# A change to a kernel

A Trainium2 kernel in Tile for eight cores. Each change is traced through the code before it is run; then its result is given, and at the end why.

## The inputs

From the reference program:

~~~python
kernel_name = 'mk_decoder_postln_d1_seqx_r4_aa685f'
~~~

The reference program's inputs, by name, type and shape, before any split over the cores:

~~~text
x: bfloat16 [8, 256, 512]
ctx_2048: bfloat16 [8, 256, 512]
mask_Bx1x2048_fk1: bfloat16 [8, 1, 512]
L0_attn_Wq: bfloat16 [512, 512]
L0_attn_Wk: bfloat16 [512, 512]
L0_attn_Wv: bfloat16 [512, 512]
L0_attn_Wu: bfloat16 [512, 512]
L0_attn_Wo: bfloat16 [512, 512]
L0_xattn_Wq: bfloat16 [256, 256]
L0_xattn_bq: bfloat16 [256]
L0_xattn_Wk: bfloat16 [256, 256]
L0_xattn_bk: bfloat16 [256]
L0_xattn_Wv: bfloat16 [256, 256]
L0_xattn_bv: bfloat16 [256]
L0_ffn_router_weight: bfloat16 [16, 512]
L0_ffn_router_bias: bfloat16 [16]
L0_ffn_gate_up_proj: bfloat16 [16, 512, 1024]
L0_ffn_gate_up_proj_bias: bfloat16 [16, 1024]
L0_ffn_down_proj: bfloat16 [16, 512, 512]
L0_ffn_down_proj_bias: bfloat16 [16, 512]
~~~

## The kernel

This version passes the check below. Parts that the changes do not touch are left out, as marked.

~~~python
from contextlib import ExitStack
import numpy as np
import ml_dtypes
import concourse.bass as bass
from concourse import mybir
from concourse.libnrt import PhysicalAddress, get_dma_mask_from_physical
from concourse.replica_groups import logical_to_physical_core_id
BF = mybir.dt.bfloat16
I32 = mybir.dt.int32
F32 = mybir.dt.float32
ACT = mybir.ActivationFunctionType
ALU = mybir.AluOpType
AX = mybir.AxisListType
# ... lines 14 to 24 left out
def routes(arm, r):
    base = arm.logical - arm.logical % 8
    src = arm.pa.phys
# ... lines 28 to 32 left out
def const_table():
    p = np.arange(128)
    ident = np.eye(128)
    blk = (p[:, None] // 32 == p[None, :] // 32) / 32.0
    o = np.arange(128)
    seln = []
# ... lines 39 to 42 left out
    e4 = (p[:, None] == 32 * np.arange(4)[None, :] + 16) * 1.0
    um = (p[:, None] < p[None, :]) * 1.0
    iota = np.broadcast_to(p[None, :], (128, 128))
    tb = np.tile(np.arange(4), 8)
    vals = np.stack([np.broadcast_to(p[:, None], (128, 32)), np.broadcast_to(tb[None, :] + 1, (128, 32)), np.zeros((128, 32))], axis=2)
    return np.concatenate([ident, blk, *seln, e4, um, iota, vals.reshape(128, 96)], axis=1).astype(ml_dtypes.bfloat16)
def kernel(tc, ins, outs):
# ... lines 50 to 52 left out
    V, A, G, T, S = nc.vector, nc.scalar, nc.gpsimd, nc.tensor, nc.sync
    with tc.sbuf_pool(name="w", bufs=1) as W:
        def tile(shape, dt=BF, name=None):
            return W.tile(shape, dt, name=name)
# ... lines 57 to 61 left out
        A.dma_start(out=ct[:, 0:256], in_=table[:, 0:256])
        ident = ct[:, 0:128]
        blk = ct[:, 128:256]
        seln = [ct[:, 256:384], ct[:, 384:512]]
        e4 = ct[:, 512:516]
        um = ct[:, 516:644]
        iota = ct[:, 644:772]
# ... lines 69 to 88 left out
        G.dma_start(out=smp[:], in_=ins["mask_Bx1x2048_fk1"][0, 0, :].rearrange("(c p) -> p c", p=128))
        tmb = tile([128, 512], name="tmb")
        G.dma_start(out=tmb[:], in_=ins["mask_Bx1x2048_fk1"][0, 0, :].partition_broadcast(128))
        rw = tile([16, 512], name="rw")
        G.dma_start(out=rw[:], in_=ins["L0_ffn_router_weight"][:, :])
        rb = tile([1, 16], name="rb")
        G.dma_start(out=rb[:], in_=ins["L0_ffn_router_bias"][:].unsqueeze(0))
        gub = tile([4, 1024], name="gub")
        G.dma_start(out=gub[:], in_=ins["L0_ffn_gate_up_proj_bias"][:, :])
        db = tile([16, 512], name="db")
        G.dma_start(out=db[:], in_=ins["L0_ffn_down_proj_bias"][:, :])
# ... lines 100 to 104 left out
        warm = tile([128, 512], name="warm")
# ... lines 106 to 116 left out
        vaug = tile([128, 4, 16, 32], name="vaug")
# ... lines 118 to 126 left out
        onesq = tile([128, 128], name="onesq")
        G.memset(onesq[:], 1.0)
        onef = tile([128, 1], F32, name="onef")
# ... lines 130 to 133 left out
        vals = ct[:, 772:868].rearrange("p (i v) -> p i v", v=3)
# ... lines 135 to 137 left out
        gvm = gub[:].rearrange("e (d m t) -> e m t d", m=4, t=2)
        bq = tile([128, 4, 2, 4], F32, name="bq")
        rwT = tile([128, 4, 16], name="rwT")
        pf = tile([128, 1], F32, name="pf")
        dump = tile([128, 8], F32, name="dump")
        x1b = tile([128, 2, 512], name="x1b")
        ksb = tile([128, 4, 512], name="ksb")
        qsb = tile([128, 4, 512], name="qsb")
        bqk = tile([128, 8], F32, name="bqk")
        smf = tile([128, 4], F32, name="smf")
        def layernorm(pool, src, out, tag):
            st = pool.tile([128, 6], F32, name="st" + tag)
            V.bn_stats(st[:], src)
            mv = pool.tile([128, 2], F32, name="mv" + tag)
            V.bn_aggr(mv[:], st[:])
            rs = pool.tile([128, 1], F32, name="rs" + tag)
            G.tensor_scalar(rs[:], mv[:, 1:2], 1e-5, None, ALU.add)
            G.tensor_tensor(rs[:], rs[:], mhalf[:], ALU.pow)
            yield
            V.tensor_scalar(out, src, mv[:, 0:1], rs[:], ALU.subtract, ALU.mult)
        def run(*gens):
            gens = list(gens)
            while gens:
                for g in list(gens):
                    if next(g, "end") == "end":
                        gens.remove(g)
        order = ExitStack()
        order.enter_context(tc.manual_schedule(engines={mybir.EngineType.PE, mybir.EngineType.DVE, mybir.EngineType.Activation}))
        with tc.sbuf_pool(name="pa", bufs=1) as PA, tc.psum_pool(name="psa", bufs=1) as PS:
            def tr(name):
                return PS.tile([128, 1024], BF, name=name, tag="tr", bufs=2)
            def mm(name):
                return PS.tile([128, 512], F32, name=name, tag="mm", bufs=6)
# ... lines 171 to 215 left out
            pb = mm("pb")
# ... lines 217 to 265 left out
            def kproj(g):
# ... lines 267 to 269 left out
                A.activation(ksb[:, g], p[:], ACT.Identity, bias=bqk[:, 4 + g:5 + g])
            def vproj(c):
                p = mm("pv")
# ... lines 273 to 275 left out
                V.tensor_scalar(vaug[:, c, :, :16], p[:, :256].rearrange("p (h d) -> p h d", h=16), smf[:, c:c + 1], None, ALU.mult)
            def ytrans(a):
                pt = tr("pyT")
                for k in range(4):
                    T.transpose(pt[:, k * 128:(k + 1) * 128], y[:, a, k::4], ident)
                if a == 0:
                    A.activation(yT[:, :, a * 128:(a + 1) * 128], pt[:, :512].rearrange("p (k t) -> p k t", k=4), ACT.Copy)
                else:
                    V.tensor_copy(yT[:, :, a * 128:(a + 1) * 128], pt[:, :512].rearrange("p (k t) -> p k t", k=4))
            def oproj(a):
                p = mm("pz")
                T.matmul(p[:], lhsT=ident, rhs=xs[:, a], start=True, stop=False)
# ... lines 288 to 290 left out
            def vones(c):
                V.tensor_copy(vaug[:, c, :, 16:17], smp[:, c:c + 1].unsqueeze(1).to_broadcast([128, 16, 1]))
            wtrans("k")
            wtrans("v")
            A.activation(dead[:], eps[:], ACT.Exp)
# ... lines 296 to 300 left out
            ln0 = layernorm(PA, pz0[:], x1b[:, 0], "a0")
            kproj(1)
            pz1 = oproj(1)
            next(ln0)
            ln1 = layernorm(PA, pz1[:], x1b[:, 1], "a1")
            next(ln1)
            vproj(0)
            next(ln0, 0)
# ... lines 309 to 313 left out
            next(ln1, 0)
            vproj(2)
            for g in range(4):
                p = mm("pqg")
                for a in range(2):
                    T.matmul(p[:], lhsT=waug["q"][:, a, 4 * g:4 * g + 4, :].rearrange("p h d -> p (h d)"), rhs=x1b[:, a, :], start=(a == 0), stop=(a == 1))
                if g % 2 == 0:
                    V.tensor_scalar(qsb[:, g], p[:], bqk[:, g:g + 1], None, ALU.add)
                else:
                    A.activation(qsb[:, g], p[:], ACT.Identity, bias=bqk[:, g:g + 1])
# ... lines 324 to 327 left out
        early.close()
        late = ExitStack()
        WL = late.enter_context(tc.sbuf_pool(name="wl", bufs=1))
        def tile(shape, dt=BF, name=None):
            return WL.tile(shape, dt, name=name)
        x2b = tile([128, 2, 512], name="x2b")
# ... lines 334 to 348 left out
        posi = pair([128, 16], I32, "posi")
        ri = pair([128, 16], I32, "ri")
        rf = pair([128, 16], F32, "rf")
        nrf = pair([128, 16], F32, "nrf")
        ci = pair([128, 16], I32, "ci")
        cb = pair([128, 16], BF, "cb")
        hot = pair([128, 16, 128], BF, "hot")
        sqh = tile([128, 6, 128], F32, name="sqh")
# ... lines 357 to 361 left out
        idg = pair([128, 8], I32, "idg")
        ids = pair([128, 8], I32, "ids")
# ... lines 364 to 366 left out
        ctn = pair([1, 1], I32, "ctn")
        zo = pair([128, 512], BF, "zo")
        zp = pair([128, 3, 512], BF, "zp")
        yo = pair([128, 512], BF, "yo")
        yall = pair([128, 8, 512], BF, "yall")
        cc_ = ExitStack()
        cc = cc_.enter_context(tc.collective(replica_groups=GROUPS, shared_outs=[xd[0][:, :], xd[1][:, :], sp[:], zp[0][:], zp[1][:], yall[0][:], yall[1][:]], sems=12))
        sx, ss, sz, sy = (cc.sems[i:i + 2] for i in (0, 2, 4, 6))
        sl, zl, yl, sq_ = cc.sems[8:12]
        passed = cc.remote_sem_update_broadcast(sq_).ins
        bank = {}
        def fin(name, shape, dt=F32):
            return bank["pool"].tile(shape, dt, name=name, tag="fin", bufs=1)
        def router(a):
            p = fin("pxT2", [128, 512], BF)
            for k in range(4):
                T.transpose(p[:, k * 128:(k + 1) * 128], x2b[:, a, k::4], ident)
            V.tensor_copy(xT2[:, a], p[:].rearrange("p (k t) -> p k t", k=4))
            yield
            pl = fin("pl", [128, 16])
            T.matmul(pl[:], lhsT=ones[:, :128], rhs=rb[:], start=True, stop=False)
            for k in range(4):
                T.matmul(pl[:], lhsT=xT2[:, a, k, :], rhs=rwT[:, k, :], start=False, stop=(k == 3))
            V.tensor_copy(lgx[:, a, :16], pl[:])
            V.max(t8[:, a], lgx[:, a, :16])
            V.tensor_scalar(nm[:, a:a + 1], t8[:, a, 0:1], -1.0, None, ALU.mult)
            A.activation(ee[:, a], lgx[:, a, :16], ACT.Exp, bias=nm[:, a:a + 1])
            if a:
                A.activation(dead1[:], ee[:, 1, 0:1], ACT.Silu)
            V.memset(t8[:, a, 4:8], -3e38)
            V.match_replace(mr[:, a], t8[:, a], lgx[:, a], 3e38)
            yield
            V.scalar_tensor_tensor(em[:, a], mr[:, a, :16], 1e38, ee[:, a], ALU.is_ge, ALU.mult, accum_out=sm[:, a:a + 1])
            V.reciprocal(rsm[:, a:a + 1], sm[:, a:a + 1])
            V.tensor_scalar(sc[:, a], em[:, a], rsm[:, a:a + 1], None, ALU.mult)
            G.tensor_copy(scb_[:, a], sc[:, a])
            V.tensor_copy(mysc[:, a, :, 0], sc[:, a, bass.ds(mine, 4)])
        def exchange(a):
            S.dma_start(out=xd[a][0:128, :], in_=x2b[:, a])
            for arm in tc.SwitchCoreId([mybir.EngineType.Pool]):
                rts = [routes(arm, (arm.logical % 8) ^ x) for x in (1, 2, 3)]
                assert all(n == 16 for _, n in rts)
                for x in (1, 2, 3):
                    cc.remote_dma(sp[:, a, x - 1], sc[:, a], remote_sem=ss[a], local_sem=sl, **rts[x - 1][0])
                for x in (1, 2, 3):
                    cc.remote_dma(xd[a][128 * x:128 * x + 128, :], x2b[:, a], remote_sem=sx[a], local_sem=sl, **rts[x - 1][0])
                cc.wait_inc(sl, 96, acquire_for_writing=[x2b[:, a], sc[:, a]])
            cc.wait_inc(ss[a], 48, acquire=[sp[:, a]])
            cc.wait_inc(sx[a], 48, acquire=[xd[a][:, :]])
            if a == 0:
                cc.wait_inc(sq_, passed.remote_sem_inc(), acquire=[xd[0][:, :]])
        def spread(a, c0):
            V.tensor_tensor(cho[a][:], iota[:, c0:c0 + 2].unsqueeze(1).to_broadcast([128, 16, 2]), cb[a][:].unsqueeze(2).to_broadcast([128, 16, 2]), ALU.is_equal)
            V.tensor_scalar(rhs[a][:, :, 0, :], cho[a][:], pf[:], None, ALU.mult)
            V.tensor_tensor(rhs[a][:, :, 1:3, :], cho[a][:].unsqueeze(2).to_broadcast([128, 16, 2, 2]), vals[:, 16 * a:16 * a + 16, 1:3].unsqueeze(3).to_broadcast([128, 16, 2, 2]), ALU.mult)
        def collect(a, lo, hi):
            n = hi - lo
            pl = fin("plist", [128, n, 3, 2])
            for i in range(4 * lo, 4 * hi):
                T.matmul(pl[:, i // 4 - lo], lhsT=hot[a][:, i, :], rhs=rhs[a][:, i], start=(i % 4 == 0), stop=(i % 4 == 3))
            l, t, e = ls[a][:, lo:hi], lt[a][:, lo:hi], le[a][:, lo:hi]
            V.tensor_copy(l, pl[:])
            def slots(t):
                return t[:, 2 * lo:2 * hi].rearrange("p (e h) -> p e h", h=2)
            V.scalar_tensor_tensor(t, l[:, :, 1, :], 128.0, l[:, :, 0, :], ALU.mult, ALU.add)
            V.tensor_scalar(slots(idg[a]), t, -128.0, 0.0, ALU.add, ALU.max)
            V.tensor_scalar(e, l[:, :, 1, :], 0.0, None, ALU.is_equal)
            V.tensor_tensor(e, e, slots(dump), ALU.mult)
            V.scalar_tensor_tensor(slots(ids[a]), t, -128.0, e, ALU.add, ALU.add)
            V.tensor_scalar(slots(ssc[a]), l[:, :, 2, :], 1.0 / 1.702, None, ALU.mult)
        def lists(a):
            V.tensor_copy(mysc[:, a, :, 1:4].rearrange("p e t -> p t e"), sp[:, a, :, bass.ds(mine, 4)])
            flat = mysc[:, a].rearrange("p e t -> p (e t)")
            V.tensor_scalar(mk[a][:], flat, 0.0, None, ALU.is_gt)
            pp = fin("ppre", [128, 2, 16])
            m4 = mk[a][:].rearrange("p (e t) -> p e t", t=4)
            p4 = pp[:, 0].rearrange("p (e t) -> p e t", t=4)
            T.matmul(pp[:, 0], lhsT=um, rhs=mk[a][:], start=True, stop=False)
            for n in (1, 2, 3):
                T.matmul(p4[:, :, n:4], lhsT=onesq[:], rhs=m4[:, :, 0:4 - n], start=False, stop=(n == 3))
            T.matmul(pp[:, 1], lhsT=onesq[:], rhs=mk[a][:], start=True, stop=True)
            V.tensor_scalar(off[a][:], mk[a][:], 8192.0, -8192.0, ALU.mult, ALU.add)
            V.tensor_tensor(posi[a][:], pp[:, 0], off[a][:], ALU.add)
            V.tensor_reduce(cnt[a][:], pp[:, 1].rearrange("p (e t) -> p e t", t=4), AX.X, ALU.add)
            V.tensor_scalar(ri[a][:], posi[a][:], 127, None, ALU.bitwise_and)
            V.tensor_scalar(ci[a][:], posi[a][:], 7, None, ALU.arith_shift_right)
            V.tensor_copy(rf[a][:], ri[a][:])
            V.tensor_copy(cb[a][:], ci[a][:])
            V.tensor_copy(vals[:, 16 * a:16 * a + 16, 2], flat)
            V.tensor_reduce(cmx[a][:], cnt[a][0:1, :], AX.X, ALU.max)
            V.tensor_copy(ctn[a][:], cmx[a][:])
# ... lines 458 to 479 stand in the diff
                G.indirect_dma_start(out=xg[:, h], out_offset=None, in_=xd[a][:, :], in_offset=bass.IndirectOffsetOnAxis(ap=cols[h], axis=0))
            return xg
        def cols(t, b):
# ... lines 483 to 662 stand in the diff
        PEE = [mybir.EngineType.PE]
        wgv = wgu[:].rearrange("p e k (d m t) -> p e k m t d", m=4, t=2)
        def block(a, xg, ev, scol, bcol, wcol):
            if isinstance(ev, int):
                def wg(k, m, t):
                    return wgv[:, ev, k, m, t, :]
                def wd(m):
                    return wdn[:, ev, m, :]
            else:
                def wg(k, m, t):
# ... lines 673 to 700 stand in the diff
                yy = WL.tile([128, 512], BF, name="yy", bufs=4)
# ... lines 702 to 710 stand in the diff
            n = nc.values_load(ctn[a][0:1, 0:1], min_val=0, max_val=512, skip_runtime_bounds_check_because=why)
            with tc.If(n > 256):
                spread(a, 2)
                collect(a, 0, 4)
                evs = WL.tile([1, 4], I32, name="evs")
                V.tensor_copy(evs[:], iota[0:1, 0:4])
                with tc.For_i(0, 4) as e:
                    cur = WL.tile([128, 2], I32, name="curg")
                    V.tensor_copy(cur[:], idg[a][:, bass.ds(e * 2, 2)])
                    cus = WL.tile([128, 2], I32, name="curs")
                    V.tensor_copy(cus[:], ids[a][:, bass.ds(e * 2, 2)])
                    cuw = WL.tile([128, 2], F32, name="curw")
                    V.tensor_copy(cuw[:], ssc[a][:, bass.ds(e * 2, 2)])
                    cub = WL.tile([128, 2, 4], F32, name="curb")
                    V.tensor_copy(cub[:], bq[:, bass.ds(e, 1), :, :].rearrange("p a t m -> p (a t) m"))
# ... lines 726 to 732 stand in the diff
                for x in (1, 2, 3):
                    rt, n = routes(arm, (arm.logical % 8) ^ x)
                    assert n == 16
                    cc.remote_dma(zp[a][:, x - 1], zd[a][128 * x:128 * x + 128, :], remote_sem=sz[a], local_sem=zl, **rt)
                cc.wait_inc(zl, 48, acquire_for_writing=[zd[a][:, :]])
            cc.wait_inc(sz[a], 48, acquire=[zp[a][:]])
        def last(a):
            scr = fin("psc", [16, 128], BF)
            T.transpose(scr[:], scb_[:, a], ident)
            V.tensor_copy(scT[:, a * 128:(a + 1) * 128], scr[:])
            ps = fin("pf", [128, 512])
            T.matmul(ps[:], lhsT=scT[:, a * 128:(a + 1) * 128], rhs=db[:], start=True, stop=False)
            T.matmul(ps[:], lhsT=ident, rhs=x2b[:, a], start=False, stop=False)
            if a == 1:
                wm = PS.tile([128, 512], F32, name="pwm", tag="pdn", bufs=2)
                for i in range(10):
                    T.matmul(wm[:], lhsT=ident, rhs=warm[:], start=True, stop=True)
# ... lines 750 to 756 stand in the diff
                if me == 0:
                    cc.wait_inc(sy[a], sum(routes(arm, r)[1] for r in range(1, 8)), acquire=[yall[a][:]])
                else:
                    rt, n = routes(arm, 0)
                    cc.remote_dma(yall[a][:, me], yo[a][:], remote_sem=sy[a], local_sem=yl, **rt)
                    cc.wait_inc(yl, bin(rt["dma_engine_mask"]).count("1"), acquire_for_writing=[yo[a][:]])
        def store(a):
            with tc.If(pid == 0):
# ... lines 765 to 799 stand in the diff
~~~

## The check

Each version is built for the chip and then run in the instruction-level simulator with its race detector on. The run must end, and the outputs must be finite and agree with the reference within bounds. A version can fail by a data race, a semaphore race, a deadlock, NaN or inf, wrong values, a read of memory that it has not written, or a refusal by the build. The simulator fills memory that was never written with NaN and refuses most reads of bytes that still belong to an earlier tile. Tile gives a tile its slot at its first write; tiles of one tag take their slots in the order in which the code first writes them, while other ready work may be reordered; a deadlock over slots is found when the kernel is built.

## Change 1, to the kernel above

~~~diff
--- before.py
+++ after.py
@@ -458,22 +458,23 @@
             yield
             spread(a, 0)
             A.activation(nrf[a][:], ri[a][:], ACT.Copy, scale=-1.0)
-            for i in range(10, 16):
-                A.activation(sqh[:, i - 10, :], iota, ACT.Square, bias=nrf[a][:, i:i + 1])
-            A.activation(hot[a][:, 10:16, :], sqh[:], ACT.Relu, bias=onef[:], scale=-1.0)
             def hots(lo, hi):
                 for i in range(lo, hi):
                     V.tensor_scalar(hot[a][:, i, :], iota, rf[a][:, i:i + 1], None, ALU.is_equal)
+            def squares(lo, hi):
+                for i in range(lo, hi):
+                    A.activation(sqh[:, i - 10, :], iota, ACT.Square, bias=nrf[a][:, i:i + 1])
             hots(0, 4)
+            squares(10, 13)
             if a == 0:
                 collect(a, 0, 1)
-                hots(4, 10)
                 xg[a, 0] = gather(a, cols(idg[a], 0), "xga0")
-                yield
-                collect(a, 1, 4)
-            else:
-                hots(4, 10)
-                collect(a, 0, 4)
+            yield
+            squares(13, 16)
+            A.activation(hot[a][:, 10:16, :], sqh[:], ACT.Relu, bias=onef[:], scale=-1.0)
+            hots(4, 10)
+            yield
+            collect(a, 1 - a, 4)
         def gather(a, cols, tag):
             xg = WL.tile([128, 2, 512], BF, name="xg", tag=tag, bufs=1)
             for h in range(2):
@@ -483,180 +484,184 @@
             return [t[:, 2 * b + h:2 * b + h + 1] for h in range(2)]
         xg = {}
         osb = tile([128, 4, 512], name="osb")
-        with tc.sbuf_pool(name="pb", bufs=1) as PB:
-            psb = ExitStack()
-            PS = psb.enter_context(tc.psum_pool(name="psb", bufs=1, reuse_waits="tile"))
-            bank["pool"] = PS
-            rw_ = [PB.tile([128, 4, 8, 16], BF, name="rw_%d" % o) for o in range(2)]
-            ctl_f = tile([1, 1], I32, name="ctl_f")
-            qk = PB.tile([128, 2], F32, name="qk")
-            def den(g):
-                o, b = g // 2, g % 2
-                pd = fin("pd", [128, 4, 4])
-                for c in range(4):
-                    T.matmul(pd[:, c, :], lhsT=osb[:, g, c * 128:(c + 1) * 128], rhs=e4, start=True, stop=True)
-                de = PB.tile([128, 4, 4], F32, name="de", bufs=2)
-                V.tensor_scalar(de[:], pd[:], 1e-30, None, ALU.max)
-                rd = PB.tile([128, 4, 4], F32, name="rd", bufs=2)
-                V.reciprocal(rd[:], de[:])
-                V.tensor_copy(rw_[o][:, :, 4 * b:4 * b + 4, :], rd[:].unsqueeze(3).to_broadcast([128, 4, 4, 16]))
-            def finish(o):
-                pn = fin("pn", [128, 512]) if o == 0 else bank["pool"].tile([128, 512], F32, name="pn", tag="pdn", bufs=2)
-                for b in range(2):
-                    T.matmul(pn[:], lhsT=seln[b], rhs=osb[:, 2 * o + b], start=(b == 0), stop=(b == 1))
-                ns = PB.tile([128, 512], F32, name="ns", bufs=2)
-                if o:
-                    A.activation(ns[:], pn[:], ACT.Copy)
-                else:
-                    V.tensor_copy(ns[:], pn[:])
-                yield
-                pr = fin("prd", [128, 512])
-                for c in range(4):
-                    T.matmul(pr[:, c * 128:(c + 1) * 128], lhsT=rw_[o][:, c].rearrange("p h d -> p (h d)"), rhs=ident, start=True, stop=True)
-                at = PB.tile([128, 512], F32, name="at", bufs=2)
-                V.tensor_tensor(at[:], pr[:], ns[:], ALU.mult)
-                V.tensor_tensor(at[:], at[:], x1b[:, o], ALU.add)
-                yield
-                yield from layernorm(PB, at[:], x2b[:, o], "b%d" % o)
-            def squared(i, g):
-                src = (qsb, ksb)[i]
-                s = PB.tile([128, 512], BF, name="sqk", bufs=8)
-                G.tensor_tensor(s[:], src[:, g], src[:, g], ALU.mult)
-                return s
-            def guard():
+        PB = late.enter_context(tc.sbuf_pool(name="pb", bufs=1))
+        psb = ExitStack()
+        PS = psb.enter_context(tc.psum_pool(name="psb", bufs=1, reuse_waits="tile"))
+        bank["pool"] = PS
+        rw_ = [PB.tile([128, 4, 8, 16], BF, name="rw_%d" % o) for o in range(2)]
+        ctl_f = tile([1, 1], I32, name="ctl_f")
+        qk = PB.tile([128, 2], F32, name="qk")
+        def den(g):
+            o, b = g // 2, g % 2
+            pd = fin("pd", [128, 4, 4])
+            for c in range(4):
+                T.matmul(pd[:, c, :], lhsT=osb[:, g, c * 128:(c + 1) * 128], rhs=e4, start=True, stop=True)
+            de = PB.tile([128, 4, 4], F32, name="de", bufs=2)
+            V.tensor_scalar(de[:], pd[:], 1e-30, None, ALU.max)
+            rd = PB.tile([128, 4, 4], F32, name="rd", bufs=2)
+            V.reciprocal(rd[:], de[:])
+            V.tensor_copy(rw_[o][:, :, 4 * b:4 * b + 4, :], rd[:].unsqueeze(3).to_broadcast([128, 4, 4, 16]))
+        def finish(o):
+            pn = fin("pn", [128, 512]) if o == 0 else bank["pool"].tile([128, 512], F32, name="pn", tag="pdn", bufs=2)
+            for b in range(2):
+                T.matmul(pn[:], lhsT=seln[b], rhs=osb[:, 2 * o + b], start=(b == 0), stop=(b == 1))
+            ns = PB.tile([128, 512], F32, name="ns", bufs=2)
+            if o:
+                A.activation(ns[:], pn[:], ACT.Copy)
+            else:
+                V.tensor_copy(ns[:], pn[:])
+            yield
+            pr = fin("prd", [128, 512])
+            for c in range(4):
+                T.matmul(pr[:, c * 128:(c + 1) * 128], lhsT=rw_[o][:, c].rearrange("p h d -> p (h d)"), rhs=ident, start=True, stop=True)
+            at = PB.tile([128, 512], F32, name="at", bufs=2)
+            V.tensor_tensor(at[:], pr[:], ns[:], ALU.mult)
+            V.tensor_tensor(at[:], at[:], x1b[:, o], ALU.add)
+            yield
+            yield from layernorm(PB, at[:], x2b[:, o], "b%d" % o)
+        def squared(i, g):
+            src = (qsb, ksb)[i]
+            s = PB.tile([128, 512], BF, name="sqk", bufs=8)
+            G.tensor_tensor(s[:], src[:, g], src[:, g], ALU.mult)
+            return s
+        def guard():
+            yield
+            yield
+            for i in (1, 0):
                 yield
                 yield
-                for i in (1, 0):
-                    yield
-                    yield
-                    p = fin("psq", [128, 512])
-                    for g in range(4):
-                        T.matmul(p[32 * g:32 * g + 32, :], lhsT=blk[:, 0::4], rhs=sqs[i, g][:], start=True, stop=True)
-                    V.tensor_reduce(qk[:, i:i + 1], p[:], AX.X, ALU.max)
-                ub = PB.tile([128, 1], F32, name="ub")
-                V.tensor_tensor(ub[:], qk[:, 0:1], qk[:, 1:2], ALU.mult)
-                ui = PB.tile([128, 1], BF, name="ui")
-                V.tensor_scalar(ui[:], ub[:], (60.0 / 32) ** 2, None, ALU.is_le)
-                yield
-                p = fin("pgd", [128, 1])
-                T.matmul(p[:], lhsT=onesq[:], rhs=ui[:], start=True, stop=True)
-                V.tensor_scalar(ctl_f[:], p[0:1, :], -1.0, 128.0, ALU.mult, ALU.add)
-                yield
-                flags.append(nc.values_load(ctl_f[0:1, 0:1], min_val=0, max_val=128, skip_runtime_bounds_check_because="128 less a count of at most 128"))
-            def prep():
-                V.tensor_copy(pf[:], vals[:, 0, 0:1])
-                V.tensor_scalar(dump[:, 0::2], pf[:].to_broadcast([128, 4]), 640.0, None, ALU.add)
-                V.tensor_scalar(dump[:, 1::2], pf[:].to_broadcast([128, 4]), 768.0, None, ALU.add)
-                gv = gub[:].rearrange("e (n t) -> e n t", t=2)
-                V.tensor_scalar(gv[:, :, 1], gv[:, :, 1], 1.0, None, ALU.add)
-                yield
-                pr = fin("prw", [128, 64], BF)
-                for k in range(4):
-                    T.transpose(pr[:, k * 16:(k + 1) * 16], rw[:, k::4], ident[:16, :16])
-                V.tensor_copy(rwT[:], pr[:].rearrange("p (k e) -> p k e", k=4))
-                yield
-                pq0 = fin("pq0", [128, 2, 4, 4])
-                for t in range(2):
-                    for m in range(4):
-                        T.matmul(pq0[:, t, m, :], lhsT=gvm[:, m, t, :], rhs=ident[0:4, 0:4], start=True, stop=True)
-                V.tensor_copy(bq[:].rearrange("p e t m -> p t m e"), pq0[:])
-            def exact(lo, hi):
-                with tc.If(flags[0] > 0), tc.sbuf_pool(name="pg", bufs=1) as PG:
-                    pen = PG.tile([128, 512], F32, name="pen")
-                    V.tensor_scalar(pen[:], tmb[:], 1e6, -1e6, ALU.mult, ALU.add)
-                    with tc.For_i(lo, hi) as g:
-                        kh = PG.tile([32, 4, 512], BF, name="kh")
-                        qh = PG.tile([32, 4, 512], BF, name="qh")
-                        vh = PG.tile([128, 4, 4, 32], BF, name="vh")
-                        V.tensor_copy(vh[:], vaug[:, :, bass.ds(g * 4, 4), :])
+                p = fin("psq", [128, 512])
+                for g in range(4):
+                    T.matmul(p[32 * g:32 * g + 32, :], lhsT=blk[:, 0::4], rhs=sqs[i, g][:], start=True, stop=True)
+                V.tensor_reduce(qk[:, i:i + 1], p[:], AX.X, ALU.max)
+            ub = PB.tile([128, 1], F32, name="ub")
+            V.tensor_tensor(ub[:], qk[:, 0:1], qk[:, 1:2], ALU.mult)
+            ui = PB.tile([128, 1], BF, name="ui")
+            V.tensor_scalar(ui[:], ub[:], (60.0 / 32) ** 2, None, ALU.is_le)
+            yield
+            p = fin("pgd", [128, 1])
+            T.matmul(p[:], lhsT=onesq[:], rhs=ui[:], start=True, stop=True)
+            V.tensor_scalar(ctl_f[:], p[0:1, :], -1.0, 128.0, ALU.mult, ALU.add)
+            yield
+            flags.append(nc.values_load(ctl_f[0:1, 0:1], min_val=0, max_val=128, skip_runtime_bounds_check_because="128 less a count of at most 128"))
+        def prep():
+            V.tensor_copy(pf[:], vals[:, 0, 0:1])
+            V.tensor_scalar(dump[:, 0::2], pf[:].to_broadcast([128, 4]), 640.0, None, ALU.add)
+            V.tensor_scalar(dump[:, 1::2], pf[:].to_broadcast([128, 4]), 768.0, None, ALU.add)
+            gv = gub[:].rearrange("e (n t) -> e n t", t=2)
+            V.tensor_scalar(gv[:, :, 1], gv[:, :, 1], 1.0, None, ALU.add)
+            yield
+            pr = fin("prw", [128, 64], BF)
+            for k in range(4):
+                T.transpose(pr[:, k * 16:(k + 1) * 16], rw[:, k::4], ident[:16, :16])
+            V.tensor_copy(rwT[:], pr[:].rearrange("p (k e) -> p k e", k=4))
+            yield
+            pq0 = fin("pq0", [128, 2, 4, 4])
+            for t in range(2):
+                for m in range(4):
+                    T.matmul(pq0[:, t, m, :], lhsT=gvm[:, m, t, :], rhs=ident[0:4, 0:4], start=True, stop=True)
+            V.tensor_copy(bq[:].rearrange("p e t m -> p t m e"), pq0[:])
+        def exact(lo, hi):
+            with tc.If(flags[0] > 0), tc.sbuf_pool(name="pg", bufs=1) as PG:
+                pen = PG.tile([128, 512], F32, name="pen")
+                V.tensor_scalar(pen[:], tmb[:], 1e6, -1e6, ALU.mult, ALU.add)
+                with tc.For_i(lo, hi) as g:
+                    kh = PG.tile([32, 4, 512], BF, name="kh")
+                    qh = PG.tile([32, 4, 512], BF, name="qh")
+                    vh = PG.tile([128, 4, 4, 32], BF, name="vh")
+                    V.tensor_copy(vh[:], vaug[:, :, bass.ds(g * 4, 4), :])
+                    for j in range(4):
+                        r = slice(32 * j, 32 * j + 32)
+                        V.tensor_copy(kh[:, j], ksb[r, bass.ds(g, 1), :].rearrange("p a s -> p (a s)"))
+                        V.tensor_copy(qh[:, j], qsb[r, bass.ds(g, 1), :].rearrange("p a s -> p (a s)"))
+                    with tc.For_i(0, 4) as c:
                         for j in range(4):
                             r = slice(32 * j, 32 * j + 32)
-                            V.tensor_copy(kh[:, j], ksb[r, bass.ds(g, 1), :].rearrange("p a s -> p (a s)"))
-                            V.tensor_copy(qh[:, j], qsb[r, bass.ds(g, 1), :].rearrange("p a s -> p (a s)"))
-                        with tc.For_i(0, 4) as c:
-                            for j in range(4):
-                                r = slice(32 * j, 32 * j + 32)
-                                p = fin("pfd", [128, 512])
-                                T.matmul(p[:], lhsT=qh[:, j, bass.ds(c * 128, 128)], rhs=kh[:, j], start=True, stop=True)
-                                dm = PG.tile([128, 512], F32, name="dm")
-                                V.tensor_tensor(dm[:], p[:], tmb[:], ALU.mult)
-                                V.tensor_tensor(dm[:], dm[:], pen[:], ALU.add)
-                                mx = PG.tile([128, 1], F32, name="mx")
-                                V.tensor_reduce(mx[:], dm[:], AX.X, ALU.max)
-                                V.tensor_scalar(mx[:], mx[:], -1.0, None, ALU.mult)
-                                eb = PG.tile([128, 512], BF, name="eb")
-                                A.activation(eb[:], dm[:], ACT.Exp, bias=mx[:])
-                                pt = fin("pft", [128, 4, 128], BF)
-                                for s in range(4):
-                                    T.transpose(pt[:, s, :], eb[:, s * 128:(s + 1) * 128], ident)
-                                et = PG.tile([128, 4, 128], BF, name="et")
-                                V.tensor_copy(et[:], pt[:])
-                                pv = fin("pfv", [32, 128])
-                                for s in range(4):
-                                    T.matmul(pv[:], lhsT=vh[:, s, j, :], rhs=et[:, s, :], start=(s == 0), stop=(s == 3))
-                                ov = PG.tile([32, 128], F32, name="ov")
-                                V.tensor_tensor(ov[:], pv[:], tmb[0:32, bass.ds(c * 128, 128)], ALU.mult)
-                                V.tensor_copy(osb[r, bass.ds(g, 1), bass.ds(c * 128, 128)].rearrange("p a t -> p (a t)"), ov[:])
-                    if lo:
-                        den(2)
-            def first():
-                den(0)
-                den(1)
-                yield
-                yield from finish(0)
-                yield
-                yield from router(0)
-                exchange(0)
-                yield
-                yield
-                yield from lists(0)
-            units = [(g, c, j) for g in range(4) for c in range(4) for j in range(4)]
-            groups = [units[i:i + 3] for i in range(0, 64, 3)]
-            flags = []
-            po, pes, work, crit = {}, {}, [guard(), prep()], []
-            sqs = {(i, g): squared(i, g) for i in (1, 0) for g in range(4)}
-            def dots(i):
-                pes[i] = PS.tile([128, 3, 512], F32, name="pe", bufs=2)
-                for n, (g, c, j) in enumerate(groups[i]):
-                    r = slice(32 * j, 32 * j + 32)
-                    T.matmul(pes[i][:, n], lhsT=ksb[r, g, c * 128:(c + 1) * 128], rhs=qsb[r, g, :], start=True, stop=True)
-            def step(queue):
-                while queue and next(queue[0], "end") == "end":
-                    queue.pop(0)
-            dots(0)
-            dots(1)
-            for i, us in enumerate(groups):
-                ex = PB.tile([128, 3, 512], BF, name="ex", bufs=4)
-                A.activation(ex[:, :len(us)], pes[i][:, :len(us)], ACT.Exp)
-                if i + 2 < len(groups):
-                    dots(i + 2)
-                for n, (g, c, j) in enumerate(us):
-                    r = slice(32 * j, 32 * j + 32)
-                    if c == 0 and j == 0:
-                        po[g] = PS.tile([128, 512], F32, name="po", tag="po", bufs=1)
-                    T.matmul(po[g][r, :], lhsT=vaug[:, c, 4 * g + j, :], rhs=ex[:, n], start=(c == 0), stop=(c == 3))
-                    if c == 3 and j == 3:
-                        V.tensor_tensor(osb[:, g], po[g][:], tmb[:], ALU.mult)
-                        if g == 2:
-                            work.append(den(2) for _ in range(1))
-                if i == 11:
-                    while not flags:
-                        step(work)
-                    exact(0, 2)
-                    crit.append(first())
-                if i >= 1:
-                    step(crit)
+                            p = fin("pfd", [128, 512])
+                            T.matmul(p[:], lhsT=qh[:, j, bass.ds(c * 128, 128)], rhs=kh[:, j], start=True, stop=True)
+                            dm = PG.tile([128, 512], F32, name="dm")
+                            V.tensor_tensor(dm[:], p[:], tmb[:], ALU.mult)
+                            V.tensor_tensor(dm[:], dm[:], pen[:], ALU.add)
+                            mx = PG.tile([128, 1], F32, name="mx")
+                            V.tensor_reduce(mx[:], dm[:], AX.X, ALU.max)
+                            V.tensor_scalar(mx[:], mx[:], -1.0, None, ALU.mult)
+                            eb = PG.tile([128, 512], BF, name="eb")
+                            A.activation(eb[:], dm[:], ACT.Exp, bias=mx[:])
+                            pt = fin("pft", [128, 4, 128], BF)
+                            for s in range(4):
+                                T.transpose(pt[:, s, :], eb[:, s * 128:(s + 1) * 128], ident)
+                            et = PG.tile([128, 4, 128], BF, name="et")
+                            V.tensor_copy(et[:], pt[:])
+                            pv = fin("pfv", [32, 128])
+                            for s in range(4):
+                                T.matmul(pv[:], lhsT=vh[:, s, j, :], rhs=et[:, s, :], start=(s == 0), stop=(s == 3))
+                            ov = PG.tile([32, 128], F32, name="ov")
+                            V.tensor_tensor(ov[:], pv[:], tmb[0:32, bass.ds(c * 128, 128)], ALU.mult)
+                            V.tensor_copy(osb[r, bass.ds(g, 1), bass.ds(c * 128, 128)].rearrange("p a t -> p (a t)"), ov[:])
+                if lo:
+                    den(2)
+        def first():
+            den(0)
+            den(1)
+            yield
+            yield from finish(0)
+            yield
+            yield from router(0)
+            exchange(0)
+            yield
+            yield from lists(0)
+        units = [(g, c, j) for g in range(4) for c in range(4) for j in range(4)]
+        groups = [units[i:i + 3] for i in range(0, 64, 3)]
+        flags = []
+        po, pes, work, crit = {}, {}, [guard(), prep()], []
+        sqs = {(i, g): squared(i, g) for i in (1, 0) for g in range(4)}
+        def dots(i):
+            pes[i] = PS.tile([128, 3, 512], F32, name="pe", bufs=2)
+            for n, (g, c, j) in enumerate(groups[i]):
+                r = slice(32 * j, 32 * j + 32)
+                T.matmul(pes[i][:, n], lhsT=ksb[r, g, c * 128:(c + 1) * 128], rhs=qsb[r, g, :], start=True, stop=True)
+        def step(queue):
+            while queue and next(queue[0], "end") == "end":
+                queue.pop(0)
+        dots(0)
+        dots(1)
+        for i, us in enumerate(groups):
+            ex = PB.tile([128, 3, 512], BF, name="ex", bufs=4)
+            A.activation(ex[:, :len(us)], pes[i][:, :len(us)], ACT.Exp)
+            if i + 2 < len(groups):
+                dots(i + 2)
+            for n, (g, c, j) in enumerate(us):
+                r = slice(32 * j, 32 * j + 32)
+                if c == 0 and j == 0:
+                    po[g] = PS.tile([128, 512], F32, name="po", tag="po", bufs=1)
+                T.matmul(po[g][r, :], lhsT=vaug[:, c, 4 * g + j, :], rhs=ex[:, n], start=(c == 0), stop=(c == 3))
+                if c == 3 and j == 3:
+                    V.tensor_tensor(osb[:, g], po[g][:], tmb[:], ALU.mult)
+                    if g == 2:
+                        work.append(den(2) for _ in range(1))
+            if i == 11:
+                while not flags:
                     step(work)
-            while work:
+                exact(0, 2)
+                crit.append(first())
+            if i >= 1:
+                step(crit)
                 step(work)
-            exact(2, 4)
-            order.close()
-            late.enter_context(tc.manual_schedule(engines={mybir.EngineType.Pool}))
-            psb.close()
-            PS = bank["pool"] = late.enter_context(tc.psum_pool(name="psd", bufs=1, reuse_waits="tile"))
-            run(*crit)
-            den(3)
-            run(finish(1))
+        while work:
+            step(work)
+        exact(2, 4)
+        psb.close()
+        PS = bank["pool"] = late.enter_context(tc.psum_pool(name="psd", bufs=1, reuse_waits="tile"))
+        Q = crit[0] if crit else iter(())
+        F = finish(1)
+        pool_order = ExitStack()
+        pool_order.enter_context(tc.manual_schedule(engines={mybir.EngineType.Pool}))
+        next(Q, 0)
+        den(3)
+        next(F)
+        next(Q, 0)
+        next(F)
+        run(Q)
         def more(a, e):
             xg[a, e] = gather(a, cols(idg[a], e), "xg%s%d" % ("ab"[a], e))
         why = "a count of passed tokens of one half, or an expert's number"
@@ -673,28 +678,30 @@
                     return wgv[:, bass.ds(ev, 1), k, m, t, :].rearrange("p a d -> p (a d)")
                 def wd(m):
                     return wdn[:, bass.ds(ev, 1), m, :].rearrange("p a d -> p (a d)")
-            px = PS.tile([128, 4, 256], BF, name="px", bufs=1)
-            for h in range(2):
-                for k in range(4):
-                    T.transpose(px[:, k, h * 128:(h + 1) * 128], xg[:, h, k::4], ident)
             xx = WL.tile([128, 4, 256], BF, name="xx", bufs=2)
-            A.activation(xx[:, 0:2], px[:, 0:2], ACT.Copy)
-            V.tensor_copy(xx[:, 2:4], px[:, 2:4])
             ac = WL.tile([128, 4, 256], BF, name="ac", bufs=2)
-            for m in range(4):
+            def turn():
+                px = PS.tile([128, 4, 256], BF, name="px", bufs=1)
+                for h in range(2):
+                    for k in range(4):
+                        T.transpose(px[:, k, h * 128:(h + 1) * 128], xg[:, h, k::4], ident)
+                A.activation(xx[:, 0:2], px[:, 0:2], ACT.Copy)
+                V.tensor_copy(xx[:, 2:4], px[:, 2:4])
+            def up(m):
                 p = PS.tile([128, 2, 256], F32, name="pgu", bufs=4)
                 for t in range(2):
                     for k in range(4):
                         T.matmul(p[:, t], lhsT=wg(k, m, t), rhs=xx[:, k, :], start=(k == 0), stop=(k == 3))
-                gg = WL.tile([128, 256], BF, name="gg", bufs=2)
+                gg = WL.tile([128, 256], BF, name="gg", bufs=4)
                 V.tensor_scalar(gg[:], p[:, 0], bcol(0, m), 7.0, ALU.add, ALU.min)
-                sg = WL.tile([128, 256], BF, name="sg", bufs=2)
+                sg = WL.tile([128, 256], BF, name="sg", bufs=4)
                 A.activation(sg[:], gg[:], ACT.Silu, scale=1.702)
-                uu = WL.tile([128, 256], BF, name="uu", bufs=2)
+                uu = WL.tile([128, 256], BF, name="uu", bufs=4)
                 V.tensor_scalar(uu[:], p[:, 1], bcol(1, m), 8.0, ALU.add, ALU.min)
-                V.scalar_tensor_tensor(ac[:, m], uu[:], -6.0, sg[:], ALU.max, ALU.mult)
-            yield
-            for h in range(2):
+                def product():
+                    V.scalar_tensor_tensor(ac[:, m], uu[:], -6.0, sg[:], ALU.max, ALU.mult)
+                return product
+            def down(h):
                 p = PS.tile([128, 512], F32, name="pdn", bufs=2)
                 for m in range(4):
                     T.matmul(p[:], lhsT=ac[:, m, h * 128:(h + 1) * 128], rhs=wd(m), start=(m == 0), stop=(m == 3))
@@ -702,9 +709,11 @@
                 A.activation(yy[:], p[:], ACT.Copy, scale=wcol[h])
                 st = G.indirect_dma_start(out=zd[a][:, :], out_offset=bass.IndirectOffsetOnAxis(ap=scol[h], axis=0), in_=yy[:], in_offset=None, compute_op=ALU.add)
                 if h == 0:
-                    one = st
+                    halves.append(st)
                 else:
-                    tc.declare_no_dep(st.ins, one.ins, reason="the two halves of a block hold different tokens of one expert, and each half has dump rows of its own")
+                    tc.declare_no_dep(st.ins, halves[0].ins, reason="the two halves of a block hold different tokens of one expert, and each half has dump rows of its own")
+            halves = []
+            return turn, up, down
         def expert(a, e):
             return block(a, xg[a, e], e, cols(ids[a], e), lambda t, m: bq[:, e, t, m:m + 1], cols(ssc[a], e))
         def overflow(a):
@@ -726,7 +735,12 @@
                     cue = WL.tile([1, 1], I32, name="cure")
                     V.tensor_copy(cue[:], evs[0:1, bass.ds(e, 1)])
                     ev = nc.values_load(cue[0:1, 0:1], engines=PEE, min_val=0, max_val=3, skip_runtime_bounds_check_because=why)
-                    run(block(a, gather(a, cols(cur, 0), "xg%s0" % "ab"[a]), ev, cols(cus, 0), lambda t, m: cub[:, t, m:m + 1], cols(cuw, 0)))
+                    turn, up, down = block(a, gather(a, cols(cur, 0), "xg%s0" % "ab"[a]), ev, cols(cus, 0), lambda t, m: cub[:, t, m:m + 1], cols(cuw, 0))
+                    turn()
+                    for m in range(4):
+                        up(m)()
+                    for h in range(2):
+                        down(h)
         def reduced(a):
             S.dma_start(out=zo[a][:], in_=zd[a][0:128, :])
             for arm in tc.SwitchCoreId([mybir.EngineType.Pool]):
@@ -750,7 +764,8 @@
             T.matmul(ps[:], lhsT=ident, rhs=zo[a][:], start=False, stop=False)
             for x in range(3):
                 T.matmul(ps[:], lhsT=ident, rhs=zp[a][:, x, :], start=False, stop=(x == 2))
-            run(layernorm(WL, ps[:], yo[a][:], "f%d" % a))
+            yield
+            yield from layernorm(WL, ps[:], yo[a][:], "f%d" % a)
         def send(a):
             for arm in tc.SwitchCoreId([mybir.EngineType.Pool]):
                 me = arm.logical % 8
@@ -765,35 +780,61 @@
                 o = outs[0].rearrange("r (a p) f -> p a r f", p=128)[:, a]
                 S.dma_start(out=o[:, 0], in_=yo[a][:])
                 S.dma_start(out=o[:, 1:8], in_=yall[a][:, 1:8])
-        more(0, 1)
-        run(router(1))
-        exchange(1)
-        more(0, 2)
-        run(expert(0, 0))
-        more(0, 3)
-        run(expert(0, 1))
-        run(expert(0, 2))
-        run(lists(1))
-        more(1, 0)
-        more(1, 1)
-        run(expert(0, 3))
-        more(1, 2)
-        b0 = expert(1, 0)
-        next(b0)
-        overflow(0)
-        reduced(0)
-        run(b0)
-        more(1, 3)
-        run(expert(1, 1))
-        last(0)
-        send(0)
-        run(expert(1, 2))
-        run(expert(1, 3))
+        def heat(n):
+            wm = PS.tile([128, 512], F32, name="pwm", tag="pdn", bufs=2)
+            for i in range(n):
+                T.matmul(wm[:], lhsT=ident, rhs=warm[:], start=True, stop=True)
+        R, N, L = router(1), lists(1), last(0)
+        def after_last0():
+            next(L, 0)
+            send(0)
+        side = {
+            (0, 0, 0): lambda: (next(F, 0), more(0, 1), next(R)),
+            (0, 0, 1): lambda: next(R),
+            (0, 0, 2): lambda: (next(R, 0), exchange(1), more(0, 2)),
+            (0, 1, 0): lambda: more(0, 3),
+            (0, 1, 2): lambda: next(N),
+            (0, 1, 3): lambda: next(N),
+            (0, 2, 0): lambda: next(N),
+            (0, 2, 1): lambda: (next(N, 0), more(1, 0)),
+            (0, 2, 3): lambda: more(1, 1),
+            (0, 3, 2): lambda: more(1, 2),
+            (1, 0, 0): lambda: (todo.pop(0)(), overflow(0), reduced(0)),
+            (1, 0, 2): lambda: more(1, 3),
+            (1, 1, 2): lambda: next(L),
+            (1, 1, 3): lambda: next(L),
+            (1, 2, 0): after_last0,
+        }
+        heat(5)
+        todo, was = [], None
+        for a in range(2):
+            for e in range(4):
+                turn, up, down = expert(a, e)
+                if was is None:
+                    turn()
+                    next(F)
+                else:
+                    turn()
+                for m in range(4):
+                    todo.append(up(m))
+                    if len(todo) > 1:
+                        todo.pop(0)()
+                    if m == 0 and was is not None:
+                        was(0)
+                        was(1)
+                    if (a, e, m) in side:
+                        side[a, e, m]()
+                was = down
+        todo.pop(0)()
+        was(0)
+        was(1)
         overflow(1)
         reduced(1)
         store(0)
-        last(1)
+        run(last(1))
         send(1)
         store(1)
+        pool_order.close()
+        order.close()
         cc_.close()
         late.close()
~~~

### Trace

**Step 1. Hunks.**
- H1, `lists`: squares split (10,13)/(13,16), one more `yield`, `collect(a, 1 - a, 4)` for both halves. Buffers `sqh`, `hot[a]`, `xg`.
- H2: pool `pb` moves into `late`; the extra yield after `exchange(0)` goes; `order.close()` leaves this point; the Pool order gets its own stack; Q, `den(3)` and F are stepped by hand.
- H3, `block`: returns `turn, up, down`; gg/sg/uu go from 2 to 4 bufs; the product becomes a closure.
- H4: overflow calls those closures.
- H5: `last` becomes a generator with a yield while `ps` (tag `fin`) is live.
- H6: `heat`, the `side` table, a pipelined main loop, closing of the two orders.

**Step 2. H1.** Does every hot column exist before its matmul?
- For a=0, `hots(0, 4)` precedes `collect(a, 0, 1)`, which reads i=0..3.
- `squares(13, 16)`, the Relu into 10:16 and `hots(4, 10)` precede `collect(0,1,4)`, which reads i=4..15.
- For a=1, `collect(1,0,4)` reads 0..15, all written by then. Index `i - 10` runs 0..5 in `sqh` [128,6,128].
- `sqh` serves both halves; the a=1 squares wait on the a=0 Relu, a dependence Tile records. `nrf[a]` is written before the first square. Covered.

**Step 3. H2, the attention loop.** 64 units give 22 groups, i=0..21; `first()` is appended at i=11, so 11 crit steps.
- Yields: after `den(1)` (i=11); finish(0) three (12, 13, 14); one (15); router two (16, 17); exchange then one (18); lists' first part (19); spread, collect(0,0,1) and gather (20); the remaining squares and hots (21).
- Left over: only `collect(0,1,4)`. `next(Q, 0)` runs it, the second `next(Q, 0)` returns the default, and `run(Q)` removes the spent generator.
- `fin` in `psb` has one slot: pn, pr, pxT2, pl, ppre and plist are each copied out before the next yield. No fin tile crosses a step.

**Step 4. PSUM of `psd`.** fin 1, pdn 2, px 1 (4·256·2 = 2048 bytes), pgu 4 (2·256·4 = 2048 bytes each): 8 banks. That matches the eight 2 KiB banks per partition which the Trainium skill's page on PSUM gives. `heat` uses `pdn`, adding no bank.

**Step 5. finish(1).** `F` is created after `bank["pool"]` is rebound, so its `pdn` and `fin` come from `psd`.
- First next: `pn` to `ns`. It needs osb[2..3], complete after `exact(2, 4)`. Second next: `pr`, which reads `rw_[1]` from `den(2)` and `den(3)`, both earlier.
- Third next, after `turn()`: bn_stats to the layernorm yield. Fourth, `next(F, 0)` at (0,0,0): writes x2b[:,1].
- The same lambda then calls `next(R)`, which transposes `x2b[:, 1]`. Writer before reader. `st`, `at` and `rs` live in PB, which now stays open to `late.close()`.

**Step 6. `side` generators.**
- R: (0,0,0), (0,0,1), then `next(R, 0)` at (0,0,2) finishes sc/scb_, followed by `exchange(1)`.
- N: three nexts meet its three yields; `next(N, 0)` at (0,2,1) runs the collect that writes idg[1], then `more(1, 0)`.
- L: next at (1,1,2) reaches its own yield, (1,1,3) layernorm's yield, (1,2,0) the end, then `send(0)`.
- xg: [0,1] at (0,0,0), [0,2] at (0,0,2), [0,3] at (0,1,0), [1,0] at (0,2,1), [1,1] at (0,2,3), [1,2] at (0,3,2), [1,3] at (1,0,2). Each precedes the expert that looks it up, so no KeyError.

**Step 7. Can `ps` of `last(0)` block the single fin slot?** It is live from (1,1,2) to (1,2,0). Entries between are only next(L), next(L) and `after_last0`; `overflow(0)`'s collect came at (1,0,0), and N and R are finished. The next fin write is `overflow(1)` or `last(1)`. No later fin write stands before the last read of `ps` in DVE order.

**Step 8. The product pipeline.**
- First expert: m=0, todo=[p0], no pop. m=1: pop p0. m=3: pop p2, leaving [p3].
- Next expert m=0: append, pop the old p3, then `was(0)`, `was(1)` read `ac` with all four columns written.
- (1,0,0): pops the old p3, runs both downs, then `todo.pop(0)()` writes the new ac[:,0]; todo is empty. m=1: no pop; m=2 pops p1; the steady state returns.
- End: one product remains, popped before the last `was(0)`.
- `up` is a function, so gg, sg, uu and m are bound per call. At most two generations of sg and uu are live against 4 bufs. Columns and order agree.

**Step 9. Slots across `overflow(0)`.** At (1,0,0), xx(1,0) and ac(1,0) are live, each with bufs=2.
- xx(0,3) was last read by the ups of (0,3); ac(0,3) was last read by the downs just issued. One slot is free for each loop tile.
- ac(1,0) was first written by the extra pop, before the If, so its slot is taken in code order.
- px has been copied out; both pdn tiles are drained by `A.activation(yy...)`. xga0 was consumed by expert (0,0).
- Overflow rewrites idg[0], ids[0] and ssc[0] after the gathers and downs of half 0 are issued; the WAR edges are Tile's. Nothing here runs out.

**Step 10. Could the longer manual order deadlock?** PE, DVE and Activation, and Pool after its order opens, now follow the code to the end.
- A cycle needs an instruction waiting on a later one in the code. Pool stops in `exchange(1)`, which needs R, finished earlier; DVE waits for `rs` from Pool before that point.
- ACT's yy waits on the store four tiles back; those stores stand earlier in Pool order than `reduced(0)`.
- `last(0)` waits for zp from peers, sent from their (1,0,0) position, which needs nothing later from this core. `send(0)` on core 0 waits for peers whose sends need only their own `last(0)`.
- Code order is therefore a valid execution on all cores. The Trainium skill does not say how two open manual orders combine; the visible enters and closes nest.

**Step 11. Semaphores and DRAM.** `sl`, `ss`, `sx` and `sz` keep counts 96, 48, 48, 48; each wait stays with its issues. `declare_no_dep` still pairs the halves of one block through `halves[0]`. Stores of successive experts into zd[a] keep their tracked order, which the Trainium skill's DMA page demands for accumulates on the same bytes. `reduced(0)` follows the last half-0 down, and `reduced(1)` follows `was(1)` of (1,3).

**Step 12. Space.** Growth is three tags, two more 512-byte tiles each: 3 KiB. PB lies above WL, opened earlier and alive throughout in both versions, so PB's longer life does not raise the stacked peak unless space is shared otherwise. The declarations left out prevent a full sum, so a residual risk of refusal stands.

**Step 13. Operands.** No new engine and memory pairing appears: products read SBUF, `heat` reads `ident` and `warm`, both read by the old `last`. The split Square calls keep their operands.

**Step 14. Weighing.** No fault followed from any step. The riskiest new access is `last(0)` reading `ps` after a yield, closed by the absence of another fin write before `after_last0`; next is `ac` at (1,0,0), closed by `todo.pop(0)()`. Remaining doubt: the unseen space sum and the overlap of the two manual orders. The forecast is a pass.

Verdict before the run: it passes the check (chance of passing: 77 in 100).

### Result

The version passed the check.

## Why change 1 passed

A near version deadlocked:

~~~text
concourse.bass_interp.DeadlockException: Deadlock detected!
Tile sg_9117 (needed by I-9031, BassTileConditionalBlock from kernel.py::721) is waiting for a slot of tag 'sg' (without tag= or offset=, a tile's tag is its name) of pool 'wl' (bufs=4); only 1 of that tag's slots is held (by sg_8999), but this control-flow block can't start until as many are free as its body uses.
If the tiles on a line above must be live at the same time, raise bufs= for their tag or give some of them another tag.
Core 0, ins I-9190, InstDMACopy from kernel.py::745 deadlocked waiting for instruction I-9179, InstDMACopy from kernel.py::710 to complete in instruction I-9190
[cut]
~~~

From that version to this one:

~~~diff
--- before.py
+++ after.py
@@ -800,5 +800,5 @@
             (0, 2, 3): lambda: more(1, 1),
             (0, 3, 2): lambda: more(1, 2),
-            (1, 0, 0): lambda: (overflow(0), reduced(0)),
+            (1, 0, 0): lambda: (todo.pop(0)(), overflow(0), reduced(0)),
             (1, 0, 2): lambda: more(1, 3),
             (1, 1, 2): lambda: next(L),
~~~

The weakest place is `(1, 0, 0)`, where in the near version `overflow(0)` opens `with tc.If(n > 256):` between an expert's first `up` and its product. At m=0 of expert (1,0), the loop appends the new product, pops the old one and runs both downs. The new product is still owed, and it is the only reader of that `sg` and `uu`.

The block's body calls `up(m)()` four times, and `sg` has bufs=4. The near version's message gives the deciding rule: the block "can't start until as many are free as its body uses", while one slot is held by sg_8999, likely the tile of that first `up`. The pending product was queued behind the block under the manual order, and the block waited for the product's slot. The DMA line printed after it is likely a consequence.

`todo.pop(0)()` ahead of `overflow(0)` issues the product first, so the slot can be released. `uu` has the same exposure; the message names only `sg`. The products of half 1 are popped before `overflow(1)`. In the old kernel, `next(b0)` stopped at a `yield` after all four products, so no product was owed there.

On a chip. No chip run of this version is shown, and a pass in the simulator leaves that open.

The trace in hindsight. The forecast was right, but the slot rule behind it was missed. Step 8 saw `todo.pop(0)()` empty the queue and counted "at most two generations of sg and uu" against 4, without the four that the block's body wants. Step 9 checked xx, ac, px, pdn and xga0 across the block but never `sg` or `uu`.

Step 10: "Code order is therefore a valid execution" does not follow; the near version keeps code order and deadlocks. Also false there: "`send(0)` on core 0 waits for peers". `wait_inc` executes nothing by default; later uses of `yall[a]`, in `store`, wait. Its line on `yy` is too wide as well: four tiles back from the `yy` of (1,2) are the stores of (1,0), issued at (1,1,0), after `reduced(0)`.

Step 14 ranked `ps` as riskiest; the held `sg` was. Step 12 rested on left-out declarations. The pass settles space and the two manual orders for the simulator.

To carry over. When a software pipeline defers a consumer past a Tile conditional or loop block, count for every tag the body writes whether the slots it needs are free without anything issued after the block.
